# A change to a kernel

A Trainium2 kernel in raw Bass. Each change is traced through the code before it is run; then its result is given, and at the end why.

## The inputs

The reference program's inputs, by name, type and shape:

~~~text
L0_attn_X: float32 [2, 2048, 512]
L0_attn_ln_g: float32 [512]
L0_attn_ln_b: float32 [512]
L0_attn_Wq: float32 [512, 512]
L0_attn_bq: float32 [512]
L0_attn_Wk: float32 [512, 512]
L0_attn_bk: float32 [512]
L0_attn_Wv: float32 [512, 512]
L0_attn_bv: float32 [512]
L0_attn_Wo: float32 [512, 512]
L0_attn_bo: float32 [512]
L0_ffn_gate_up_packed: int32 [2816, 64]
L0_ffn_gate_up_scales: float16 [4, 2816]
L0_ffn_down_packed: int32 [512, 176]
L0_ffn_down_scales: float16 [11, 512]
~~~

## The kernel

This version passes the check below. Parts that the changes do not touch are left out, as marked.

~~~python
# ... lines 1 to 7 stand in the diff
U16 = mybir.dt.uint16
ALU = mybir.AluOpType
ACT = mybir.ActivationFunctionType
AX = mybir.AxisListType
B, S, D, H, DH = 2, 2048, 512, 16, 32
T = B * S
I = 1408
IC = I // 128
KC = D // 128
NT = T // 512
# ... lines 18 to 23 stand in the diff
A0 = C0 + 90112
X0 = A0 + 45056
H0 = X0 + 32768
XB0 = H0 + 20480
XR0 = XB0 + 8192
QS0 = A0
KP0 = C0 + 65536
LAG = 9
NE = 4
class Signal:
    def __init__(self, nc, name, step=1):
        self.sem, self.step, self.n, self.turn = nc.alloc_semaphore(name), step, 0, {}
    def up(self, key=None):
        self.n += self.step
        if key is not None:
            self.turn[key] = self.n
        return self.sem, self.step
    def at(self, key):
        return self.sem, self.turn.get(key, 0)
    def now(self):
        return self.sem, self.n
    def mark(self, key):
        self.turn[key] = self.n
class Ring:
# ... lines 48 to 55 left out
    def of(self, key):
        return self.banks[self.place[key] % len(self.banks)]
# ... lines 58 to 60 left out
    def wait_ge(self, sem, value):
        if self.e is not None:
            assert value > 0, sem.name
            if self.seen.get(sem.name, 0) < value:
                self.seen[sem.name] = value
                self.e.wait_ge(sem, value)
    def then_inc(self, sem, value):
        return self
# ... lines 69 to 72 left out
    def activation(self, *a, **k):
        return self.e.activation(*a, **k) if self.e else self
    def tensor_tensor(self, *a, **k):
        return self.e.tensor_tensor(*a, **k) if self.e else self
    def tensor_scalar(self, *a, **k):
        return self.e.tensor_scalar(*a, **k) if self.e else self
    def scalar_tensor_tensor(self, *a, **k):
        return self.e.scalar_tensor_tensor(*a, **k) if self.e else self
# ... lines 81 to 90 left out
    def memset(self, *a, **k):
        return self.e.memset(*a, **k) if self.e else self
# ... lines 93 to 97 left out
        return self.e.dma_start(*a, **k) if self.e else self
class Prog:
    def __init__(self, nc, a):
        self.nc, self.a, self.nuid = nc, a, 0
# ... lines 102 to 108 stand in the diff
        self.b = [bank[0][:, :], bank[1][:, :]] + [pair[i][:, n, :] for i in range(3) for n in range(2)]
        self.signals = []
        self.constants()
# ... lines 112 to 119 left out
    def at(self, shape, dt, off):
        self.nuid += 1
        return self.nc.alloc_sbuf_tensor_at(f"sb{self.nuid}", list(shape), dt, offset=BASE + off)
# ... lines 123 to 126 left out
    def constants(self):
# ... lines 128 to 134 left out
        self.idh = take([128, 128], F16, 256)
# ... lines 136 to 138 left out
        self.ones = take([128, 32], F32, 128)
# ... lines 140 to 146 left out
        self.bias = take([128, 4, 4], F32, 64)
        self.bvb = take([128, 512], F32, 2048)
        self.bob = take([128, 512], F32, 2048)
        self.sg = take([128, 22, 4], F32, 352)
        self.sd = take([128, 4, 11], F32, 176)
        self.junk = take([128, 512], BF16, 1024)
# ... lines 153 to 166 stand in the diff
        self.xr = [self.at([128, 512], F32, XR0 + 2048 * i) for i in range(4)]
        self.marks = self.at([32, 4, 512], F16, H0)
        self.rows = self.at([16, 128], F32, XR0 + 7168)
# ... lines 170 to 174 left out
        self.sc16 = self.at([11, 2816 + 512], F16, A0 + 24576 + 13312)
        self.sc32 = self.at([11, 2816 + 512], F32, A0 + 24576)
    def attention_memory(self):
        self.qs = self.at([128, 4, 2, S], F16, QS0)
        self.ks = self.at([128, 4, 2, S], F16, C0)
        self.v = self.at([128, 16, D], F32, C0 + 32768)
        o = QS0 + 32768
        self.kp = [self.at([128, 4, S], F16, KP0), self.at([128, 4, S], F16, o)]
        self.qp = [self.at([128, 4, S], F16, o + 65536 - 49152 * i) for i in range(2)]
        self.avn = self.qs[:, :, :, :].rearrange("p g a s -> p g (a s)").bitcast(F32)
def rsqrt_dve(e, p, out, x, scale, eps, mult, w, done=None, key=None):
    V = p.V
    v, g, t = w[:, 0, :], w[:, 1, :], w[:, 2, :]
    e.wait_ge(*V.now())
    e.tensor_scalar(v, x, scale / mult ** 2, eps / mult ** 2, ALU.mult, ALU.add).then_inc(*V.up())
    yield
    e.wait_ge(*V.now())
    e.tensor_scalar(t.bitcast(I32), v.bitcast(I32), 1, None, ALU.logical_shift_right).then_inc(*V.up())
    yield
    e.wait_ge(*V.now())
    e.tensor_scalar(g.bitcast(I32), t.bitcast(I32), -1.0, float(0x5F3759DF), ALU.mult, ALU.add).then_inc(*V.up())
    yield
    for n in range(3):
        e.wait_ge(*V.now())
        e.tensor_tensor(t, g, g, ALU.mult).then_inc(*V.up())
        yield
        e.wait_ge(*V.now())
        e.scalar_tensor_tensor(t, t, -0.5, v, ALU.mult, ALU.mult).then_inc(*V.up())
        yield
        e.wait_ge(*V.now())
        e.scalar_tensor_tensor(out if n == 2 else g, t, 1.5, g, ALU.add, ALU.mult).then_inc(
            *(done.up(key) if done and n == 2 else V.up()))
        yield
def norm_dve(e, p, ready, done, key, scale=1.0, eps=1e-5):
    V = p.V
    st, mv, rs, w = p.st, p.mv, p.rs, p.w4
    for tb in range(4):
# ... lines 212 to 214 left out
        e.wait_ge(*V.now())
        e.bn_aggr(mv[:, tb, :], st[:, tb, :]).then_inc(*V.up())
        yield
    yield from rsqrt_dve(e, p, rs[:, :], mv[:, :, 1], scale, eps, 1.0, w)
    e.wait_ge(*V.now())
    for tb in range(4):
        x = p.xb[tb][:, :]
        e.tensor_scalar(x, x, mv[:, tb, 0:1], rs[:, tb:tb + 1], ALU.subtract, ALU.mult).then_inc(*done.up((*key, tb)))
        yield
class Ffn:
    def __init__(self, p, ph):
# ... lines 226 to 242 left out
        self.ring, self.Y = Ring(p.b[0:4]), p.b[4:8]
        if self.deq:
            self.pk_in, self.sc_in, self.vec_in, self.mk_out, self.w_out = (
                p.sign(n + x, 16) for x in ("pk_in", "sc_in", "vec_in", "mk_out", "w_out"))
            self.sc_wide, self.sc_turned, self.sc_kept = (p.sign(n + x) for x in ("sc_wide", "sc_turned", "sc_kept"))
# ... lines 248 to 250 left out
            self.vec_turned, self.vec_kept = p.sign(n + "vec_turned"), p.sign(n + "vec_kept")
        else:
            self.wg_in, self.wd_in = ([p.sign(f"{n}{x}_in{i}", 16) for i in range(IC)] for x in ("wg", "wd"))
        self.plan = list(self.order())
    def order(self):
# ... lines 256 to 264 left out
        for c in range(KC):
# ... lines 266 to 271 left out
        for tt in range(NT):
            first = deq and tt == 0
            slots = self.slots(tt)
            for i in range(IC):
                n = tt * IC + i
                for c in range(KC):
# ... lines 278 to 281 left out
                    if c == 0 and n:
                        yield "h1", n - 1
                    if c == 1 and n:
                        yield "h2", n - 1
# ... lines 286 to 289 left out
                    if first and i + 1 < IC and c < 3:
# ... lines 291 to 336 left out
    def slots(self, tt):
# ... lines 338 to 348 left out
        if tt + 1 < NT:
            first = self.deq and tt == 0
            steps = self.norm_v(tt + 1)
            place(steps[:4], v(6, 7) if first else v(1, 2), (1, 1, 1, 1))
            place(steps[4:], v(8, 9) if first else v(3, 4), (4, 2, 4, 3))
            place(self.norm_a(tt + 1), a(9, 9) if first else a(5, 6), (2, 2) if first else (1, 1, 1, 1))
# ... lines 355 to 373 left out
        tt, i = divmod(n, IC)
# ... lines 375 to 377 left out
def ffn_pe(e, p, f):
    ring = f.ring
    for what, *at in f.plan:
        if what == "scales":
            e.wait_ge(*p.set_signals.at("identity"))
            e.wait_ge(*f.sc_wide.at(1))
            for t in range(22):
                k = e.transpose(p.b[4][:, 4 * t:4 * t + 4], p.sc32[0:4, 128 * t:128 * t + 128], p.idf[0:4, 0:4])
            k.then_inc(*f.sc_turned.up(0))
            for t in range(4):
                k = e.transpose(p.b[5][:, 11 * t:11 * t + 11], p.sc32[0:11, 2816 + 128 * t:2944 + 128 * t],
                                p.idf[0:11, 0:11])
            k.then_inc(*f.sc_turned.up(1))
        elif what == "turn":
            tt, c = at
            bank, before = ring.take(("turn", tt, c))
            if before:
                e.wait_ge(*f.bank_free(before))
            elif f.ph == 1:
                e.wait_ge(*p.out.y_made.at((1, 8 + c)))
# ... lines 398 to 401 left out
        elif what == "weight":
            i, part = divmod(at[0], 3)
            r = at[0] % 2
            bank, before = ring.take(("weight", at[0]))
# ... lines 406 to 415 left out
        elif what == "group":
            tt, i, c, u = at
            bank, before = ring.take(("group", tt, i, c, u))
# ... lines 419 to 425 left out
            w = p.wg[:, IC - 1 - i, c, u, :]
            e.matmul(bank, w, p.x1[tt % 2][:, c, :], start=True, stop=False)
            e.matmul(bank, w, p.x2[tt % 2][:, c, :], start=False, stop=True).then_inc(*f.gu_done.up((tt, i, c, u)))
        elif what == "down":
            n, tb = at
            tt, i = divmod(n, IC)
            h1, h2, y = p.h1[n % 3], p.h2[n % 3], f.Y[tb]
# ... lines 433 to 436 left out
            if i == 0 and tt == 0:
                e.wait_ge(*(f.vec_kept.at(0) if f.deq else p.out.y_made.at((1, 15))))
# ... lines 439 to 442 left out
            e.matmul(y, h1[:, c], p.wd[:, i, 0, :], start=i == 0, stop=False)
            e.matmul(y, h1[:, c], p.wd[:, i, 1, :], start=False, stop=False)
            e.matmul(y, h2[:, c], p.wd[:, i, 0, :], start=False, stop=i == IC - 1).then_inc(*f.down_done.up((n, tb)))
def widen_act(e, p, f, m):
# ... lines 447 to 453 left out
    e.activation(p.w32[m % 2][:, :, :].rearrange("p g (q b) -> p g q b", b=4),
                 p.vv[:, :, o:o + 128].bitcast(F16).rearrange("p b (g q) -> p g q b", g=4), ACT.Copy,
                 scale=16384.0).then_inc(*f.widened.up(m))
def ffn_act(e, p, f, plan):
    for what, *at in plan:
# ... lines 459 to 470 stand in the diff
        elif what == "turn":
            tt, c = at
            e.wait_ge(*f.turned.at((tt, c)))
            if tt >= 2 and c == 0:
                e.wait_ge(*f.gu_done.at((tt - 2, IC - 1, KC - 1, 1)))
            e.activation(p.x1[tt % 2][:, c, :], f.ring.of(("turn", tt, c)), ACT.Copy, scale=XS).then_inc(
# ... lines 477 to 479 left out
        elif what == "weight":
            i, part = divmod(at[0], 3)
            bank = f.ring.of(("weight", at[0]))
            e.wait_ge(*f.w_turned.at(at[0]))
            if part < 2:
                e.activation(p.wg[:, IC - 1 - i, :, part, :], bank.rearrange("p (g o) -> p g o", g=4), ACT.Copy).then_inc(
                    *f.w_kept.up(at[0]))
            else:
                e.activation(p.wd[:, i, 0, :], bank, ACT.Copy).then_inc(*f.w_kept.up(at[0]))
# ... lines 489 to 492 left out
        elif what == "evac":
# ... lines 494 to 497 left out
            s = p.sg[:, IC * u + i, c:c + 1]
            e.wait_ge(*f.gu_done.at((tt, i, c, u)))
            if f.deq:
                e.wait_ge(*f.sc_kept.at(0))
            if c == 0:
# ... lines 503 to 506 left out
                e.activation(p.acc[u][n % 3][:, :], f.ring.of(("group", *at)), ACT.Copy, scale=s).then_inc(
                    *f.ev_act.up((tt, i, c, u)))
            else:
                if n >= 2:
                    e.wait_ge(*f.added.at(n - 2))
                e.activation(p.tmp[n % 2][:, :], f.ring.of(("group", *at)), ACT.Copy, scale=s).then_inc(
# ... lines 513 to 524 left out
        elif what == "h1":
# ... lines 526 to 529 left out
            e.activation(p.h1[n % 3][:, :], p.h[n % 2][:, :], ACT.Copy).then_inc(*f.h1_made.up(n))
        elif what == "down":
            n, tb = at
            tt, i = divmod(n, IC)
            if i == IC - 1:
                e.wait_ge(*f.down_done.at((n, tb)))
                if f.final(tt):
                    e.wait_ge(*f.squared.now())
# ... lines 538 to 542 left out
                e.activation(p.ysb[tb][:, :], f.Y[tb], ACT.Copy).then_inc(*f.y_copied.up((tt, tb)))
        elif what == "apply":
# ... lines 545 to 547 left out
            e.activation(x, x, ACT.Identity, scale=p.rs[:, tb:tb + 1], bias=p.w4[:, 0, tb:tb + 1]).then_inc(
                *f.normed.up((tt, tb)))
        elif what == "last" and at[0] < NT - 1:
# ... lines 551 to 553 left out
            e.activation(y, y, ACT.Copy, scale=p.r4[:, tb:tb + 1]).then_inc(*f.y_scaled.up((tt, tb)))
        elif what == "square" and not f.final(at[0]):
            tt, tb = at
            e.wait_ge(*f.y_copied.at((tt, tb)))
            if f.squared.n:
                e.wait_ge(*f.squared.now())
            e.activation(p.junk[:, :], p.ysb[tb][:, :], ACT.Square, accum_out=p.ss[:, tb:tb + 1]).then_inc(
                *f.squared.up((tt, tb)))
def decode_dve(e, p, f, i):
# ... lines 563 to 568 left out
    for m in range(5):
        if m < 4:
            e.wait_ge(*p.V.now())
# ... lines 572 to 586 left out
def ffn_dve(e, p, f, plan, gens):
    V = p.V
    for what, *at in plan:
        if what == "stat":
# ... lines 591 to 593 left out
            e.wait_ge(*V.now())
# ... lines 595 to 606 left out
        elif what == "turn":
            tt, c = at
            e.wait_ge(*f.x1_made.at((tt, c)))
            if tt >= 2 and c == 0:
                e.wait_ge(*f.gu_done.at((tt - 2, IC - 1, KC - 1, 1)))
            e.scalar_tensor_tensor(p.x2[tt % 2][:, c, :], f.ring.of(("turn", tt, c)), XS, p.x1[tt % 2][:, c, :],
                                   ALU.mult, ALU.subtract).then_inc(*f.x2_made.up((tt, c)))
        elif what == "weight":
            i, part = divmod(at[0], 3)
            if part == 2:
                e.wait_ge(*f.w_kept.at(at[0]))
                e.tensor_tensor(p.wd[:, i, 1, :], f.ring.of(("weight", at[0])), p.wd[:, i, 0, :],
                                ALU.subtract).then_inc(*f.wl_kept.up(i))
        elif what == "vectors":
            e.wait_ge(*f.vec_turned.at(0))
# ... lines 622 to 627 stand in the diff
            if c == 0 or (c == 1 and u == 1):
                continue
            a = p.acc[u][n % 3][:, :]
            e.wait_ge(*f.gu_done.at((tt, i, c, u)))
            if f.deq:
                e.wait_ge(*f.sc_kept.at(0))
            e.wait_ge(*f.acc_ready(n, c, u))
            e.scalar_tensor_tensor(a, f.ring.of(("group", *at)), p.sg[:, IC * u + i, c:c + 1], a, ALU.mult,
                                   ALU.add).then_inc(*f.ev_dve.up((tt, i, c, u)))
# ... lines 637 to 640 left out
        elif what == "silu":
# ... lines 642 to 644 left out
            elif n == NT * IC - 1:
# ... lines 646 to 648 left out
                e.tensor_tensor(p.h[n % 2][:, :], p.sil[n % 2][:, :], p.acc[1][n % 3][:, :], ALU.mult).then_inc(
                    *f.last_h.up(n))
        elif what == "h2" and at[0] == NT * IC - 1:
# ... lines 652 to 654 left out
            e.tensor_tensor(p.h2[n % 3][:, :], p.h[n % 2][:, :], p.h1[n % 3][:, :], ALU.subtract).then_inc(
                *f.last_h2.up(n))
        elif what == "last" and at[0] == NT - 1:
# ... lines 658 to 662 left out
            e.scalar_tensor_tensor(x, f.Y[tb] if f.ph else p.ysb[tb][:, :], p.r4[:, tb:tb + 1], x, ALU.mult, ALU.add).then_inc(
                *f.final_out.up((tt, tb)))
        elif what == "rms":
            tt = at[0]
            if ("r", tt) not in gens:
                e.wait_ge(*f.squared.at((tt, 3)))
                gens["r", tt] = rsqrt_dve(e, p, p.r4[:, :], p.ss[:, :], 1.0 / D, 1e-6, 0.5, p.w5, f.rms_made, tt)
# ... lines 670 to 675 left out
def isd_dve(e, p, f, tt):
    yield from rsqrt_dve(e, p, p.rs[:, :], p.mv[:, :, 1], 1.0, 1e-5, 1.0, p.w4)
    e.wait_ge(*p.V.now())
    e.scalar_tensor_tensor(p.w4[:, 0, :], p.mv[:, :, 0], -1.0, p.rs[:, :], ALU.mult, ALU.mult).then_inc(*f.isd_made.up(tt))
    yield
def gate_dve(e, p, f, n):
# ... lines 682 to 685 left out
    e.tensor_tensor(p.h[n % 2][:, :], p.sil[n % 2][:, :], p.acc[1][n % 3][:, :], ALU.mult).then_inc(*f.h_made.up(n))
def constants_pool(e, p):
    c = p.set_signals
# ... lines 689 to 695 stand in the diff
    e.wait_ge(*c.at("s0"))
    e.affine_select(out=p.mS[:, :], in_=p.mS[:, :], compare_op=ALU.is_ge, fill=NEG, base=0,
                    pattern=[[-1, 128]], channel_multiplier=1).then_inc(*c.up())
# ... lines 699 to 705 left out
    for s in range(2):
        e.wait_ge(*c.now())
# ... lines 708 to 713 left out
def ffn_pool(e, p, f, plan):
    for what, *at in plan:
        if what in ("scaled", "weight"):
            todo = [at[0]] if what == "scaled" else [at[0] + 2] if at[0] + 2 < 3 * IC else []
            for m in todo:
# ... lines 719 to 722 left out
                v = p.vv[:, :, o:o + 128].bitcast(F16).rearrange("p b (g q) -> p g q b", g=4)
                s = p.sd[:, :, i].unsqueeze(2).unsqueeze(3).broadcast_to([128, 4, 32, 4])
                e.wait_ge(p.V.sem, f.decoded.turn.get(i, 0))
                e.wait_ge(*f.sc_kept.at(1))
# ... lines 727 to 729 left out
                for g, key in ((0, (m, "half")), (2, m)):
                    g = slice(g, g + 2)
                    e.tensor_tensor(w[:, g], v[:, g], s[:, g], ALU.mult).then_inc(*f.scaled.up(key))
        elif what == "evac":
            tt, i, c, u = at
            n = tt * IC + i
            if c == 1 and u == 1:
                a = p.acc[1][n % 3][:, :]
                e.wait_ge(*f.ev_act.at((tt, i, 1, 1)))
                for x, key in halves(f, n):
                    e.tensor_tensor(a[:, x], a[:, x], p.tmp[n % 2][:, x], ALU.add).then_inc(*f.added.up(key))
# ... lines 741 to 744 left out
        elif what == "silu":
            n = at[0]
            if not (f.deq and n < IC) and n < NT * IC - 1:
# ... lines 748 to 753 left out
                e.tensor_tensor(p.h[n % 2][:, :], p.sil[n % 2][:, :], p.acc[1][n % 3][:, :], ALU.mult).then_inc(
                    *f.h_made.up(n))
        elif what == "last" and at[0] < NT - 1:
# ... lines 757 to 760 left out
            e.tensor_tensor(x, x, p.ysb[tb][:, :], ALU.add).then_inc(*f.x_out.up((tt, tb)))
        elif what == "h2" and at[0] < NT * IC - 1:
# ... lines 763 to 765 left out
                e.wait_ge(*f.down_done.at((n - 3, 3)))
            for x, key in halves(f, n):
                e.tensor_tensor(p.h2[n % 3][:, x], p.h[n % 2][:, x], p.h1[n % 3][:, x], ALU.subtract).then_inc(
# ... lines 769 to 775 stand in the diff
    if f.ph == 1:
        e.wait_ge(*p.out.stored[tt % 4].at((tt // 4, 3)))
    for tb in range(4):
        e.dma_start(p.xb[tb][:, :], f.src[tt, tb]).then_inc(*f.x_in.up(tt))
def first_sp(e, p, f):
    a = p.a
    ffn_load_sp(e, p, f, 0)
    e.dma_start(p.sc16[0:4, 0:2816], a["L0_ffn_gate_up_scales"]).then_inc(*f.sc_in.up())
    e.dma_start(p.sc16[0:11, 2816:3328], a["L0_ffn_down_scales"]).then_inc(*f.sc_in.up("all"))
# ... lines 785 to 793 left out
    e.dma_start(p.bvb[:, :], a["L0_attn_bv"].partition_broadcast(128)).then_inc(*f.vec_in.up())
# ... lines 795 to 799 left out
def ffn_sp(e, p, f, plan):
    for what, *at in plan:
# ... lines 802 to 825 left out
        elif what == "ahead":
            q = p.qkv
            e.wait_ge(*f.turned.at((NT - 1, KC - 1)))
            q.load_sp(e, 0, 0)
            e.wait_ge(*f.gu_done.at((0, IC - 1, KC - 1, 1)))
            for n in (1, 0, 2):
                q.weight_sp(e, 0, n)
class Qkv:
    def __init__(self, p):
        self.p = p
# ... lines 836 to 849 stand in the diff
                 "q_hi", "q_lo", "v_made")
        (self.normed, self.turned, self.xnt_made, self.xh_made, self.xl_made, self.wh_made, self.wl_made,
         self.proj_done, self.q_wide, self.q_hi, self.q_lo, self.v_made) = (p.sign("q_" + x) for x in names)
        self.src = p.xa.rearrange("(b n t p) d -> b n t p d", b=B, t=4, p=128)
        self.ring = [Ring(p.b[2:8]) for _ in range(B)]
# ... lines 855 to 859 left out
        for tb in range(4):
            e.dma_start(p.xb[tb][:, :], self.src[b, tt, tb]).then_inc(*self.x_in.up((b, tt)))
    def weight_sp(self, e, b, n):
        w = self.p.a["L0_attn_" + ("Wq", "Wk", "Wv")[n]].rearrange("(c p) n -> p c n", p=128)
        e.dma_start(self.raw[b][n][:, :, :], w).then_inc(*self.w_in[n].up(b))
    def norm(self, e, b, tt):
        yield from norm_dve(e, self.p, self.x_in.at((b, tt)), self.normed, (b, tt), 1.0 + 1e-5, 1e-10)
    def order(self, b):
# ... lines 868 to 882 left out
        if b == 0:
            yield from (("split", 2, c) for c in range(KC))
# ... lines 885 to 890 left out
        for tt in range(4):
# ... lines 892 to 903 left out
            if tt < 3:
                for tb in range(4):
                    yield "values", tt, tb
# ... lines 907 to 909 left out
    def bank_free(self, b, key):
# ... lines 911 to 913 left out
        return self.v_made.at((b, *at))
def qkv_project(e, p, b, tt, key, lh, ll, rh, rl):
    q = p.qkv
    bank, before = q.ring[b].take(key)
    if before:
        e.wait_ge(*q.bank_free(b, before))
    for c in range(KC):
# ... lines 921 to 923 left out
        k = e.matmul(bank, ll(c), rh(c), start=False, stop=c == KC - 1)
        if c < KC - 1:
# ... lines 926 to 928 left out
def values_pe(e, p, b, tt, tb):
    q, i, c0 = p.qkv, tt % 2, slice(128 * tb, 128 * tb + 128)
    e.wait_ge(*q.wl_made.at((b, 2, 3)))
    yield from qkv_project(e, p, b, tt, ("values", tt, tb), lambda c: q.xh[i][:, c, c0], lambda c: q.xl[i][:, c, c0],
                           lambda c: q.wh[2][:, c, :], lambda c: q.wl[2][:, c, :])
def features_pe(e, p, b, tt, f, n):
    q, i, fs = p.qkv, tt % 2, slice(128 * f, 128 * f + 128)
    e.wait_ge(*q.wl_made.at((b, n, f)))
    yield from qkv_project(e, p, b, tt, ("features", tt, f, n), lambda c: q.wh[n][:, c, fs],
                           lambda c: q.wl[n][:, c, fs], lambda c: q.xh[i][:, c, :], lambda c: q.xl[i][:, c, :])
def qkv_pe(e, p, b):
    q = p.qkv
    for what, *at in q.order(b):
        if what == "turn":
# ... lines 943 to 946 left out
            elif b == 0:
                e.wait_ge(*p.f[0].ev_dve.at((NT - 1, IC - 1, KC - 1, 1)))
            else:
                e.wait_ge(*p.out.y_made.at((0, 15)))
# ... lines 951 to 954 left out
        elif what == "features":
            tt, f, n = at
            if tt == 0 and f == 0 and n == 1:
                if b == 0:
                    e.wait_ge(*p.f[0].y_copied.at((NT - 1, 3)))
                else:
                    e.wait_ge(*p.out.y_made.at((0, 15)))
            for _ in features_pe(e, p, b, *at):
                pass
        elif what == "values":
            for _ in values_pe(e, p, b, *at):
                pass
def qkv_act(e, p, b):
    q = p.qkv
    for what, *at in q.order(b):
        if what == "turn":
# ... lines 971 to 977 left out
            e.activation(q.xnt[c % 2][:, :], p.b[c % 2], ACT.Identity, scale=p.bias[:, 0, c:c + 1],
                         bias=p.bias[:, 1, c:c + 1]).then_inc(*q.xnt_made.up((b, tt, c)))
        elif what == "split":
            n, f = at
            x = slice(128 * f, 128 * f + 128)
            e.wait_ge(*q.w_in[n].at(b))
            if n == 2 and b:
                for s in p.out.stored[0:2]:
# ... lines 986 to 992 stand in the diff
            features_act(e, p, b, *at)
def features_act(e, p, b, tt, f, n):
    q = p.qkv
    s = (4 * tt + f) * 2 + 1 - n
    e.wait_ge(*q.proj_done.at((b, "features", tt, f, n)))
# ... lines 998 to 1004 stand in the diff
    gens = {}
    for what, *at in q.order(b):
        if what == "turn":
# ... lines 1008 to 1010 left out
            if c == 0 and tt >= 2:
                e.wait_ge(*q.proj_done.at((b, "values", tt - 2, 3)))
# ... lines 1013 to 1017 left out
            e.tensor_copy(q.xh[i][:, c, :], q.xnt[c % 2][:, :]).then_inc(*q.xh_made.up((b, tt, c)))
            e.wait_ge(*q.xh_made.now())
            e.tensor_tensor(q.xl[i][:, c, :], q.xnt[c % 2][:, :], q.xh[i][:, c, :], ALU.subtract).then_inc(
                *q.xl_made.up((b, tt, c)))
        elif what == "split":
# ... lines 1023 to 1030 stand in the diff
            if at[0] not in gens:
                gens[at[0]] = q.norm(e, b, at[0])
            next(gens[at[0]], 0)
        elif what == "features":
            features_dve(e, p, b, *at)
        elif what == "values":
            values_dve(e, p, b, *at)
def features_dve(e, p, b, tt, f, n):
    q = p.qkv
    s = ((4 * tt + f) * 2 + 1 - n) % 2
    e.wait_ge(*q.q_wide.at((b, tt, f, n)))
    if b == 0 and f == 2:
        e.wait_ge(*p.f[0].final_out.at((NT - 1, 0)))
    e.tensor_copy((p.qs, p.ks)[n][:, f, 0, 512 * tt:512 * tt + 512], q.q32[s][:, :]).then_inc(
        *q.q_hi.up((b, tt, f, n)))
# ... lines 1046 to 1053 stand in the diff
        if what == "tail":
            ffn_pool(e, p, p.f[0], at)
        elif what == "features":
            features_pool(e, p, b, *at)
def features_pool(e, p, b, tt, f, n):
# ... lines 1059 to 1062 left out
    e.tensor_tensor(dst[:, f, 1, ts], q.q32[s][:, :], dst[:, f, 0, ts], ALU.subtract).then_inc(
        *q.q_lo.up((b, tt, f, n)))
def qkv_sp(e, p, b):
    q = p.qkv
    for what, *at in q.order(b):
# ... lines 1068 to 1071 left out
        elif what == "stack":
            p.att.stack_sp(e, b, 0, slice(0, 1536), "first")
class Att:
    def __init__(self, p):
# ... lines 1076 to 1078 left out
        o = KP0 + 16384
# ... lines 1080 to 1084 left out
        self.mc = [p.at([128, 4, 32], F16, o + 2688 + 256 * i) for i in range(2)]
# ... lines 1086 to 1089 left out
        names = ("high_made", "max_done", "max_red", "combined", "low_made", "row_done", "row_kept", "sc_done", "exp_done",
                 "av_done", "e_added", "sum_done", "inverted", "normed", "av_kept")
        (self.high_made, self.max_done, self.max_red, self.combined, self.low_made, self.row_done, self.row_kept,
# ... lines 1093 to 1116 left out
    def stack_sp(self, e, b, hg, x=slice(0, S), key="all"):
        p, i = self.p, hg % 2
        if key == "first":
            e.wait_ge(*p.qkv.q_lo.at((b, 2, 0, 0)))
            e.wait_ge(*p.qkv.proj_done.at((b, "values", 2, 3)))
            e.wait_ge(*p.qkv.turned.at((b, 3, 3)))
        elif hg < 2:
            e.wait_ge(*p.qkv.q_lo.at((b, 3, hg, 0)))
            if hg == 1:
                e.wait_ge(*p.qkv.proj_done.at((b, "values", 3, 3)))
        else:
            e.wait_ge(*self.exp_done.at((b, self.last_step(hg - 2), 3)))
        for j in range(4):
            rows = slice(32 * j, 32 * j + 32)
            for r, (wk, wq) in enumerate(((0, 0), (1, 0), (0, 1))):
                at, s = slice(32 * r, 32 * r + 32), self.early if key == "first" else self.stacked[i][j]
# ... lines 1133 to 1161 left out
    def order(self, b):
# ... lines 1163 to 1168 left out
        def unit():
# ... lines 1170 to 1172 left out
            for ev in got[0]:
                if ev[0] == "rows":
                    rowed.add(ev[1:])
# ... lines 1176 to 1194 left out
        for tb in range(4):
# ... lines 1196 to 1198 left out
        first = spent[0]
# ... lines 1200 to 1227 left out
        after = out[out.index(("rows", 3, 3)):]
# ... lines 1229 to 1237 left out
class MaxRing:
    def __init__(self, p):
        self.banks, self.took, self.place, self.prev, self.at = [p.b[0], p.b[1]], [], {}, {}, -1
# ... lines 1241 to 1252 left out
    def of(self, key):
        return (self.banks + [self.third])[self.place[key]]
def att_bank_free(p, b, key):
    return p.att.max_red.at((b, *key[1:])) if key[0] == "max" else p.att.row_kept.at((b, *key[1:]))
def att_pe(e, p, b):
    t, q = p.att, p.qkv
    ring, AV, RS = t.mring[b], p.b[6], p.b[7]
    values = {}
    for what, *at in t.plan[b]:
# ... lines 1262 to 1273 left out
        elif what == "max":
# ... lines 1275 to 1281 left out
            elif ring.place["max", *at] < 2:
                e.wait_ge(*q.xnt_made.at((b, 3, 2 + ring.place["max", *at])))
            else:
                e.wait_ge(*q.v_made.at((b, 3, 3)))
# ... lines 1286 to 1293 left out
        elif what == "rows":
# ... lines 1295 to 1299 left out
            e.wait_ge(*t.low_made.at((b, hg, qt)))
# ... lines 1301 to 1304 left out
        elif what == "score":
# ... lines 1306 to 1315 left out
            else:
                e.wait_ge(*q.v_made.at((b, 3, 3)))
# ... lines 1318 to 1326 left out
        elif what == "weigh":
# ... lines 1328 to 1332 left out
            elif n == 0:
                e.wait_ge(*q.q_wide.at((b, 3, 3, 0)))
                e.wait_ge(*q.v_made.at((b, 3, 3)))
# ... lines 1336 to 1352 left out
def att_act(e, p, b):
# ... lines 1354 to 1357 left out
    for i in range(2):
        e.activation(t.mc[i][:, :, :], p.mS[:, :].rearrange("p (a b) -> p a b", a=4), ACT.Copy, scale=0.0).then_inc(
            *t.high_made.up((b, "none", i)))
    for what, *at in t.plan[b]:
# ... lines 1362 to 1365 left out
        elif what == "rows":
# ... lines 1367 to 1372 left out
            e.activation(p.qp[hg % 2][96:128, 0, 512 * qt:512 * qt + 512], t.mring[b].of(("rows", hg, qt))[96:128, :],
                         ACT.Copy).then_inc(*t.row_kept.up((b, hg, qt)))
        elif what == "combine":
# ... lines 1376 to 1382 left out
            e.activation(t.mc[g][:, :, 0:4], t.nm[g][:, :, :], ACT.Copy).then_inc(*t.high_made.up((b, hg, qt)))
        elif what == "score":
# ... lines 1385 to 1393 left out
            else:
                e.wait_ge(*p.qkv.proj_done.at((b, "values", 3, 3)))
            e.activation(t.E[place][:, j, off:512], p.b[r][:, off:512], ACT.Exp).then_inc(
                *t.exp_done.up((b, n, j)))
        elif what == "weigh":
            n = at[0]
            hg, qt, kt = t.steps[n]
            if kt == 4 * qt + 3:
# ... lines 1402 to 1404 left out
                e.activation(p.avn[:, hg, 512 * qt:512 * qt + 512], p.b[6], ACT.Copy).then_inc(
# ... lines 1406 to 1410 left out
def att_dve(e, p, b):
    t = p.att
    for what, *at in t.plan[b]:
        if what == "feature_part":
            f, n, c = at
            if c == KC - 1:
# ... lines 1417 to 1420 left out
        elif what == "max":
# ... lines 1422 to 1424 left out
            x = t.mring[b].of(("max", *at))[:, 0:many * w].rearrange("p (j k) -> p j k", j=many)
            e.wait_ge(*t.max_done.at((b, *at)))
            e.reduce_max(t.pm[g][:, 4 * qb + j0:4 * qb + j0 + many, ck], x, AX.X).then_inc(*t.max_red.up((b, *at)))
        elif what == "combine":
# ... lines 1429 to 1431 left out
            e.wait_ge(*t.max_red.now())
            if 4 * hg + qt >= 2:
                e.wait_ge(*t.low_made.at((b, *divmod(4 * hg + qt - 2, 4))))
            e.reduce_max(nm, t.pm[g][:, :, 0:qt + 1], AX.X, negate=True).then_inc(*t.combined.up((b, hg, qt)))
        elif what == "low":
# ... lines 1437 to 1439 left out
            e.tensor_tensor(t.mc[g][:, :, 4:8], t.nm[g][:, :, :], t.mc[g][:, :, 0:4], ALU.subtract).then_inc(
                *t.low_made.up((b, hg, qt)))
# ... lines 1442 to 1448 left out
def invert_dve(e, p, b, hg, qt, c):
    t, V = p.att, p.V
    if c == 0:
        e.wait_ge(*t.sum_done.at((b, 40 * hg + (4, 12, 24, 40)[qt] - 1)))
        e.wait_ge(*V.now())
# ... lines 1454 to 1464 left out
def add_steps(e, p, b, n, made, many=2):
    t, off = p.att, p.att.offset(n)
    for h in range(4 // many):
# ... lines 1468 to 1471 left out
        e.tensor_tensor(x, x, t.E[t.place(n)[0]][:, c, off:512], ALU.add).then_inc(*made.up((b, n, h)))
def att_pool(e, p, b):
    t = p.att
    for what, *at in t.plan[b]:
        if what == "feature_part":
            f, n, c = at
            if c == KC - 1:
# ... lines 1479 to 1483 left out
        elif what == "level":
# ... lines 1485 to 1488 left out
            e.tensor_tensor(x, x, t.rec[:, :], ALU.mult).then_inc(*t.normed.up((b, hg, qt)))
        elif what == "wo_split":
            out_wo_pool(e, p, b, at[0])
        elif what == "av_split":
            out_split_low(e, p, b, *at, p.out.low_made)
def att_sp(e, p, b):
    t = p.att
    for what, *at in t.plan[b]:
        if what == "stack":
            t.stack_sp(e, b, at[0], slice(0 if at[0] else 1536, S))
        elif what == "rows":
# ... lines 1500 to 1503 left out
            if s.n:
                e.wait_ge(*s.now())
# ... lines 1506 to 1508 left out
        elif what == "wo":
            for j in range(4):
                e.wait_ge(*t.stacked[1][j].at((b, 3)))
            e.dma_start(p.out.wraw[:, :, :], p.a["L0_attn_Wo"].rearrange("(c p) n -> p c n", p=128)).then_inc(
                *p.out.w_in.up(b))
class Out:
    def __init__(self, p):
# ... lines 1516 to 1524 stand in the diff
        self.x_in = [p.sign(f"o_x_in{q}", 16) for q in range(4)]
        self.stored = [p.sign(f"o_stored{q}", 16) for q in range(4)]
        (self.wh_made, self.low_made, self.ah_made, self.al_made, self.biased, self.done, self.y_made) = (
            p.sign("o_" + x) for x in ("wh_made", "low_made", "ah_made", "al_made", "biased", "done", "y_made"))
        self.src = p.xa.rearrange("(b n t p) d -> b n t p d", b=B, t=4, p=128)
        self.dst = p.xc.rearrange("(b n t p) d -> b n t p d", b=B, t=4, p=128)
    def beside(self, b):
        return [0, 0, 0] + [2] * 12 + [99]
# ... lines 1533 to 1543 stand in the diff
    if q >= 2:
        e.wait_ge(*o.done.at((b, 4 * (q - 2) + 3)))
    elif q == 1:
        e.wait_ge(*p.att.exp_done.at((b, 159, 3)))
    else:
        e.wait_ge(*p.att.exp_done.at((b, p.att.last_step(2), 3)))
    e.activation(o.ah[q % 2][:, c, :], p.avn[:, c, 512 * q:512 * q + 512], ACT.Copy).then_inc(*o.ah_made.up((b, q, c)))
def out_split_low(e, p, b, q, c, made):
    o = p.out
    e.wait_ge(*o.ah_made.at((b, q, c)))
    e.tensor_tensor(o.al[q % 2][:, c, :], p.avn[:, c, 512 * q:512 * q + 512], o.ah[q % 2][:, c, :],
                    ALU.subtract).then_inc(*made.up((b, q, c)))
def out_pe(e, p, b):
    o, t = p.out, p.att
    for n in range(16):
        q, tb = divmod(n, 4)
        i, c0 = q % 2, slice(128 * tb, 128 * tb + 128)
        if n >= 8:
            e.wait_ge(*o.y_made.at((b, n - 8)))
# ... lines 1563 to 1568 left out
        for c in range(KC):
            e.wait_ge(*(o.al_made if q else o.low_made).at((b, q, c)))
            e.wait_ge(*o.low_made.at((b, "w", c)))
            e.matmul(p.b[n % 8], o.ah[i][:, c, c0], o.wh[:, c, :], start=c == 0, stop=False)
            e.matmul(p.b[n % 8], o.ah[i][:, c, c0], o.wl[:, c, :], start=False, stop=False)
            k = e.matmul(p.b[n % 8], o.al[i][:, c, c0], o.wh[:, c, :], start=False, stop=c == KC - 1)
        k.then_inc(*o.done.up((b, n)))
def out_act(e, p, b):
    for n in range(0, 12, 4):
        for c in range(KC):
            out_split_act(e, p, b, n // 4 + 1, c)
    if b:
        e.wait_ge(*p.f[0].squared.at((NT - 1, 3)))
        e.activation(p.ss[:, :], p.ss[:, :], ACT.Silu, scale=0.0).then_inc(*p.f[1].squared.up("table"))
def out_dve(e, p, b):
    o = p.out
    beside = p.qkv.norm(e, 1, 0) if b == 0 else norm_dve(e, p, p.f[1].x_in.at(0), p.f[1].normed, (0,))
    for n in range(16):
        q, tb = divmod(n, 4)
        if tb == 0 and q < 3:
            for c in range(KC):
                out_split_low(e, p, b, q + 1, c, o.al_made)
# ... lines 1591 to 1597 stand in the diff
    o = p.out
    for n in range(16):
        x = o.xr[b][n][:, :]
        e.wait_ge(*o.x_in[n // 4].at(b))
        e.tensor_tensor(x, x, p.bob[:, :], ALU.add).then_inc(*o.biased.up((b, n)))
def out_sp(e, p, b):
# ... lines 1604 to 1611 left out
        for tb in range(4):
# ... lines 1613 to 1615 left out
        e.dma_start(o.xr[b][n][:, :], o.src[b, n // 4, n % 4]).then_inc(*o.x_in[n // 4].up(b))
    e.wait_ge(*o.low_made.at((b, "w", 3)))
    if b == 0:
        for n in (1, 0, 2):
            p.qkv.weight_sp(e, 1, n)
    else:
        e.wait_ge(*p.f[0].w_out.at("all"))
    first = [x for i in range(IC) for x in ((i, 0), (i, 1)) if x[0] < IC - 1 and (x[1] == 0 or i < 5)]
    first += [(9, 1), (10, 1)]
    for n in range(16):
        if b == 1:
            for i, u in first[2 * n:2 * n + 2]:
                load_piece_sp(e, p, f, i, u)
            if n == 12:
                e.wait_ge(*o.done.at((1, 11)))
                for i in range(5, 9):
                    load_piece_sp(e, p, f, i, 1)
        e.wait_ge(*o.y_made.at((b, n)))
        e.dma_start(o.dst[b, n // 4, n % 4], o.xr[b][n][:, :]).then_inc(*o.stored[n // 4].up((b, 3)))
    if b == 1:
        load_piece_sp(e, p, f, IC - 1, 0)
def load_piece_sp(e, p, f, i, u):
    s, d = weight_pieces(p, i)[u]
    e.dma_start(s, d).then_inc(*(f.wg_in, f.wd_in)[u][i].up(0))
def tensor_program(e, p):
    ffn_pe(e, p, p.f[0])
    for b in range(B):
        qkv_pe(e, p, b)
# ... lines 1644 to 1679 left out
    for engine in (tensor_program, vector_program, scalar_program, gpsimd_program, sync_program):
# ... lines 1681 to 1702 left out
def kernel(**inputs):
# ... lines 1704 to 1708 left out
    for name in _INS:
        x = np.ascontiguousarray(inputs[name])
        arrays[name] = x
        a[name] = nc.dram_tensor(name, x.shape, mybir.dt.from_np(x.dtype), kind="ExternalInput").ap()
    a["out"] = nc.dram_tensor("out", (B, S, D), F32, kind="ExternalOutput").ap()
# ... lines 1714 to 1716 left out
~~~

## The check

Each version is built for the chip and then run in the instruction-level simulator with its race detector on. The run must end, and the outputs must be finite and agree with the reference within bounds. A version can fail by a data race, a semaphore race, a deadlock, NaN or inf, wrong values, a read of memory that it has not written, or a refusal by the build. The simulator fills memory that was never written with NaN and refuses most reads of bytes that still belong to an earlier tile.

## Change 1, to the kernel above

~~~diff
--- before.py
+++ after.py
@@ -1,7 +1,6 @@
 import concourse.bass as bass
 import concourse.mybir as mybir
 F32 = mybir.dt.float32
-F32R = mybir.dt.float32r
 F16 = mybir.dt.float16
 BF16 = mybir.dt.bfloat16
 I32 = mybir.dt.int32
@@ -18,6 +17,8 @@
 SC = float(1.0 / (32.0 ** 0.5))
 NEG = -1.0e30
 XS = 256.0
+HS = 256.0
+PS = 64.0
 BASE = 16512
 C0 = 7936
 WD0 = C0 + 45056
@@ -102,7 +103,7 @@
         self.xa = nc.dram_tensor("xa", [T, D], F32).ap()
         self.xc = nc.dram_tensor("xc", [T, D], F32).ap()
         self.dg = nc.dram_tensor("dg", [IC, 128, 1024], F16).ap()
-        self.dd = nc.dram_tensor("dd", [IC, 128, 2 * D], F32).ap()
+        self.dd = nc.dram_tensor("dd", [IC, 128, 2 * D], F16).ap()
         self.dk = nc.dram_tensor("dk", [32, 4 * S], F16).ap()
         bank = [nc.alloc_psum_tensor(f"ps{i}", [128, 512], F32) for i in range(2)]
         pair = [nc.alloc_psum_tensor(f"pp{i}", [128, 2, 512], F32) for i in range(3)]
@@ -153,14 +154,14 @@
         assert o <= C0
     def ffn_memory(self):
         self.wg = self.at([128, IC, KC, 2, 128], F16, C0 + 22528)
-        self.wd = self.at([128, IC, 2, D], F32R, WD0)
+        self.wd = self.at([128, IC, 2, D], F16, WD0)
         self.x1 = [self.at([128, KC, 512], F16, X0 + 8192 * i) for i in range(2)]
         self.x2 = [self.at([128, KC, 512], F16, X0 + 8192 * i + 4096) for i in range(2)]
         self.acc = [[self.at([128, 512], F32, A0 + 6144 * u + 2048 * i) for i in range(3)] for u in range(2)]
         self.tmp = [self.at([128, 512], F32, A0 + 12288 + 2048 * i) for i in range(2)]
         self.ysb = [self.at([128, 512], F32, A0 + 16384 + 2048 * i) for i in range(4)]
-        self.h1 = [self.at([128, 512], F32R, H0 + 2048 * i) for i in range(3)]
-        self.h2 = [self.at([128, 512], F32R, H0 + 6144 + 2048 * i) for i in range(3)]
+        self.h1 = [self.at([128, 512], F16, H0 + 2048 * i) for i in range(3)]
+        self.h2 = [self.at([128, 512], F16, H0 + 6144 + 2048 * i) for i in range(3)]
         self.sil = [self.at([128, 512], F32, H0 + 12288 + 2048 * i) for i in range(2)]
         self.h = [self.at([128, 512], F32, H0 + 16384 + 2048 * i) for i in range(2)]
         self.xb = [self.at([128, 512], F32, XB0 + 2048 * i) for i in range(4)]
@@ -459,12 +460,13 @@
         if what == "scales":
             e.wait_ge(*f.sc_in.at("all"))
             e.activation(p.sc32[0:4, 0:2816], p.sc16[0:4, 0:2816], ACT.Copy).then_inc(*f.sc_wide.up(0))
-            e.activation(p.sc32[0:11, 2816:3328], p.sc16[0:11, 2816:3328], ACT.Copy, scale=16384.0).then_inc(
+            e.activation(p.sc32[0:11, 2816:3328], p.sc16[0:11, 2816:3328], ACT.Copy, scale=16384.0 * HS).then_inc(
                 *f.sc_wide.up(1))
             e.wait_ge(*f.sc_turned.at(0))
-            e.activation(p.sg[:, :, :].rearrange("p a b -> p (a b)"), p.b[4][:, 0:88], ACT.Copy,
-                         scale=1.0 / XS).then_inc(
-                *f.sc_kept.up(0))
+            e.activation(p.sg[:, 0:IC, :].rearrange("p a b -> p (a b)"), p.b[4][:, 0:44], ACT.Copy,
+                         scale=1.0 / XS).then_inc(*f.sc_kept.up("gate"))
+            e.activation(p.sg[:, IC:2 * IC, :].rearrange("p a b -> p (a b)"), p.b[4][:, 44:88], ACT.Copy,
+                         scale=1.0 / (XS * HS)).then_inc(*f.sc_kept.up(0))
             e.wait_ge(*f.sc_turned.at(1))
             e.activation(p.sd[:, :, :].rearrange("p a b -> p (a b)"), p.b[5][:, 0:44], ACT.Copy).then_inc(
                 *f.sc_kept.up(1))
@@ -622,6 +624,7 @@
             e.tensor_copy(p.bias[:, :, :].rearrange("p a b -> p (a b)"), p.b[7][:, 0:16]).then_inc(*f.vec_kept.up(0))
             e.wait_ge(*f.vec_kept.now())
             e.tensor_scalar(p.bias[:, 2, :], p.bias[:, 2, :], SC, None, ALU.mult).then_inc(*f.vec_kept.up(1))
+            e.tensor_scalar(p.bias[:, 0:2, :], p.bias[:, 0:2, :], PS, None, ALU.mult).then_inc(*f.vec_kept.up(2))
         elif what == "evac":
             tt, i, c, u = at
             n = tt * IC + i
@@ -689,7 +692,7 @@
     e.memset(p.idf[:, :], 0.0).then_inc(*c.up("i0"))
     e.memset(p.mS[:, :], 0.0).then_inc(*c.up("s0"))
     e.memset(p.mT[:, :], 0.0).then_inc(*c.up("t0"))
-    e.memset(p.ones[:, :], 1.0).then_inc(*c.up())
+    e.memset(p.ones[:, :], 1.0 / PS).then_inc(*c.up())
     e.wait_ge(*c.at("i0"))
     e.affine_select(out=p.idf[:, :], in_=p.idf[:, :], compare_op=ALU.not_equal, fill=1.0, base=0,
                     pattern=[[-1, 128]], channel_multiplier=1).then_inc(*c.up("identity"))
@@ -769,7 +772,7 @@
                     *f.h2_made.up(key))
 def weight_pieces(p, i):
     return ((p.wg[:, IC - 1 - i, :, :, :].rearrange("p a b c -> p (a b c)"), p.dg[i]),
-            (p.wd[:, i, :, :].rearrange("p a b -> p (a b)").bitcast(F32), p.dd[i]))
+            (p.wd[:, i, :, :].rearrange("p a b -> p (a b)"), p.dd[i]))
 def ffn_load_sp(e, p, f, tt):
     if tt >= 1:
         e.wait_ge(*f.turned.at((tt - 1, KC - 1)))
@@ -836,14 +839,14 @@
         self.raw = [[p.at([128, KC, D], F32, o) for o in raw]
                     for raw in ((A0 + 24576, A0 + 32768, A0 + 65536), (C0 + 24576, C0, XR0))]
         o = QS0 + 32768
-        self.wh = [p.at([128, KC, D], F32R, o + 16384 * i) for i in range(3)]
-        self.wl = [p.at([128, KC, D], F32R, o + 16384 * i + 8192) for i in range(3)]
+        self.wh = [p.at([128, KC, D], F16, o + 16384 * i) for i in range(3)]
+        self.wl = [p.at([128, KC, D], F16, o + 16384 * i + 8192) for i in range(3)]
         self.wh[2], self.wl[2] = self.wl[2], self.wh[2]
         self.xnt = [p.at([128, 512], F32, KP0 + 16384 + 2048 * i) for i in range(2)]
         self.q32 = [p.at([128, 512], F32, KP0 + 20480 + 2048 * i) for i in range(2)]
         xo = [KP0, o + 49152]
-        self.xh = [p.at([128, KC, 512], F32R, xo[i]) for i in range(2)]
-        self.xl = [p.at([128, KC, 512], F32R, xo[i] + 8192) for i in range(2)]
+        self.xh = [p.at([128, KC, 512], F16, xo[i]) for i in range(2)]
+        self.xl = [p.at([128, KC, 512], F16, xo[i] + 8192) for i in range(2)]
         self.x_in = p.sign("q_x_in", 16)
         self.w_in = [p.sign(f"q_w_in{n}", 16) for n in range(3)]
         names = ("normed", "turned", "xnt_made", "xh_made", "xl_made", "wh_made", "wl_made", "proj_done", "q_wide",
@@ -986,7 +989,7 @@
                     e.wait_ge(*s.at((0, 3)))
             if n == 0:
                 e.wait_ge(*q.wl_made.at((b, 1, f)))
-            e.activation(q.wh[n][:, :, x], q.raw[b][n][:, :, x], ACT.Copy).then_inc(*q.wh_made.up((b, n, f)))
+            e.activation(q.wh[n][:, :, x], q.raw[b][n][:, :, x], ACT.Copy, scale=PS).then_inc(*q.wh_made.up((b, n, f)))
         elif what == "tail":
             ffn_act(e, p, p.f[0], at)
         elif what == "features":
@@ -998,7 +1001,7 @@
     if s >= 2:
         e.wait_ge(*q.q_lo.at((b, *divmod(s // 2 - 1, 4), n)))
     e.activation(q.q32[s % 2][:, :], q.ring[b].of(("features", tt, f, n)), ACT.Identity,
-                 scale=SC if n == 0 else 1.0, bias=p.bias[:, 2 + n, f:f + 1]).then_inc(
+                 scale=(SC if n == 0 else 1.0) / PS ** 2, bias=p.bias[:, 2 + n, f:f + 1]).then_inc(
         *q.q_wide.up((b, tt, f, n)))
 def qkv_dve(e, p, b):
     q = p.qkv
@@ -1023,8 +1026,8 @@
             n, f = at
             x = slice(128 * f, 128 * f + 128)
             e.wait_ge(*q.wh_made.at((b, n, f)))
-            e.tensor_tensor(q.wl[n][:, :, x], q.raw[b][n][:, :, x], q.wh[n][:, :, x], ALU.subtract).then_inc(
-                *q.wl_made.up((b, n, f)))
+            e.scalar_tensor_tensor(q.wl[n][:, :, x], q.raw[b][n][:, :, x], PS, q.wh[n][:, :, x], ALU.mult,
+                                   ALU.subtract).then_inc(*q.wl_made.up((b, n, f)))
         elif what == "tail":
             ffn_dve(e, p, p.f[0], at, gens)
         elif what == "norm":
@@ -1046,8 +1049,8 @@
 def values_dve(e, p, b, tt, tb):
     q = p.qkv
     e.wait_ge(*q.proj_done.at((b, "values", tt, tb)))
-    e.tensor_tensor(p.v[:, 4 * tt + tb, :], q.ring[b].of(("values", tt, tb)), p.bvb[:, :], ALU.add).then_inc(
-        *q.v_made.up((b, tt, tb)))
+    e.scalar_tensor_tensor(p.v[:, 4 * tt + tb, :], q.ring[b].of(("values", tt, tb)), 1.0 / PS ** 2, p.bvb[:, :], ALU.mult,
+                           ALU.add).then_inc(*q.v_made.up((b, tt, tb)))
 def qkv_pool(e, p, b):
     q = p.qkv
     for what, *at in q.order(b):
@@ -1516,9 +1519,9 @@
         self.p = p
         o = QS0 + 32768
         self.wraw = p.at([128, KC, D], F32, C0)
-        self.wh, self.wl = (p.at([128, KC, D], F32R, C0 + 8192 + 8192 * i) for i in range(2))
-        self.ah = [p.at([128, KC, 512], F32R, x) for x in (KP0, o)]
-        self.al = [p.at([128, KC, 512], F32R, x + 8192) for x in (KP0, o)]
+        self.wh, self.wl = (p.at([128, KC, D], F16, C0 + 8192 + 8192 * i) for i in range(2))
+        self.ah = [p.at([128, KC, 512], F16, x) for x in (KP0, o)]
+        self.al = [p.at([128, KC, 512], F16, x + 8192) for x in (KP0, o)]
         self.xr = [[p.at([128, 512], F32, (o + 32768 if i < 12 or b == 0 else XR0 - 24576) + 2048 * i)
                     for i in range(16)] for b in range(B)]
         self.w_in = p.sign("o_w_in", 16)
@@ -1533,11 +1536,12 @@
 def out_wo_act(e, p, b, c):
     o = p.out
     e.wait_ge(*o.w_in.at(b))
-    e.activation(o.wh[:, c, :], o.wraw[:, c, :], ACT.Copy).then_inc(*o.wh_made.up((b, c)))
+    e.activation(o.wh[:, c, :], o.wraw[:, c, :], ACT.Copy, scale=PS).then_inc(*o.wh_made.up((b, c)))
 def out_wo_pool(e, p, b, c):
     o = p.out
     e.wait_ge(*o.wh_made.at((b, c)))
-    e.tensor_tensor(o.wl[:, c, :], o.wraw[:, c, :], o.wh[:, c, :], ALU.subtract).then_inc(*o.low_made.up((b, "w", c)))
+    e.scalar_tensor_tensor(o.wl[:, c, :], o.wraw[:, c, :], PS, o.wh[:, c, :], ALU.mult, ALU.subtract).then_inc(
+        *o.low_made.up((b, "w", c)))
 def out_split_act(e, p, b, q, c):
     o = p.out
     e.wait_ge(*p.att.normed.at((b, c, q)))
@@ -1591,7 +1595,7 @@
         x = o.xr[b][n][:, :]
         e.wait_ge(*o.done.at((b, n)))
         e.wait_ge(*o.biased.at((b, n)))
-        e.tensor_tensor(x, p.b[n % 8], x, ALU.add).then_inc(*o.y_made.up((b, n)))
+        e.scalar_tensor_tensor(x, p.b[n % 8], 1.0 / PS ** 2, x, ALU.mult, ALU.add).then_inc(*o.y_made.up((b, n)))
         for _ in range(o.beside(b)[n]):
             next(beside, 0)
 def out_pool(e, p, b):
~~~

### Trace

1. The hunks in order.
 - `F32R` goes; `HS = 256.0` and `PS = 64.0` arrive.
 - DRAM `dd` becomes F16.
 - `wd`, `h1`, `h2` become F16 at the same offsets.
 - `scales`: the down scale gains HS, and the `sg` copy splits into two, with a new `sc_kept` key "gate".
 - `vectors`: one new `tensor_scalar` on `bias[:, 0:2]`, key 2 of `vec_kept`.
 - `ones` becomes 1/PS.
 - `weight_pieces` loses a bitcast.
 - Qkv `wh/wl/xh/xl` become F16; the weight split is scaled by PS; q, k and v evacuations are scaled by 1/PS².
 - Out `wh/wl/ah/al` become F16; the Wo split gains PS, its low part moves to `scalar_tensor_tensor` on GpSimd; the final add gains 1/PS².

2. Name check. Is `F32R` still used in a printed line? Its uses were `wd`, `h1`, `h2`, the Qkv four and the Out four, and all are replaced. `v` and `ones` are F32, while `kp`, `qs` and `x1` are F16. The declaration of `t.E` is left out, so nothing is concluded about it.

3. Space and overlap. `wd` spans 11·2·512·2 = 22528 bytes per partition instead of 45056, from the same WD0. `h1[i]` covers 1024 bytes of a 2048-byte pitch. `wh[i]` and `wl[i]` take 4·512·2 = 4096 bytes of 8192 each. `xh`/`xl` and `ah`/`al` likewise fill half of their 8192. Every range lies inside its old range, so no new pair of tiles overlaps. Reads and writes use the same handles, so no half is read unwritten: `wd[:, i, 0]` is written on ACT and `wd[:, i, 1]` on DVE, both under the new type.

4. `dd` path. `p.wd[:, i, :, :].rearrange("p a b -> p (a b)")` is [128, 1024] F16, and `p.dd[i]` is [128, 1024] F16. Does the removed bitcast leave a dtype mismatch, which the DMA page of the Trainium skill allows only from GpSimd? Source and destination are both F16, so there is no cast. `load_piece_sp` uses the same pair in phase 1.

5. Matmul operands. Down: `h1`/`h2` F16 against `wd` F16. Projections: `xh`/`xl` F16 against `wh`/`wl` F16. Out: `ah`/`al` against `wh`/`wl`, all F16. The outputs are unchanged [128, 512] F32 banks with the same `start`/`stop`, so each group still fits one 2 KiB bank and accumulates in FP32.

6. `sc_kept` counts. Formerly key 0 gave 1 and key 1 gave 2. Now "gate" = 1, 0 = 2, 1 = 3. Could a reader of `sg[:, 11 + i]` pass on 1? The evacuations wait on `f.sc_kept.at(0)`, value 2, behind both copies on ACT, which the PSUM page gives as a strict FIFO. GpSimd waits on `at(1)` = 3 for `sd`. The key lookup moves every value with the change. Shapes: `sg[:, 0:11, :]` flattens to 44, matching `b[4][:, 0:44]`; `11:22` matches `44:88`. The index `IC * u + i` puts u = 1 in the second half.

7. FFN algebra. Gate acc is scaled s/XS, so silu sees the true value. Up acc is scaled s/(XS·HS) in the ACT `evac` and the DVE `evac` alike, because both read `sg`; `tmp` uses the same `s`. Hence h becomes h/256. `sd` carries 16384·256·scale, so the bank for part 2 holds 256·w, and `wd0 + wd1` holds it as two F16 parts. Product: h·w, as before; the rms eps stays right. Phase 1 keeps the same `sg` and reloads the scaled `wd`.

8. F16 range in the FFN. Does 256·w overflow 65504? A 4-bit weight of magnitude 8 would need a scale near 32. For h/256, overflow would need |h| above 16 million. At the low end, F16 spacing is 2^-24, so the high and low pair keeps an absolute error near 3e-8 on h/256, which is about 8e-6 on h. That is small against ordinary h. Input magnitudes are not printed, so this remains a likelihood.

9. `vectors`. `tensor_copy` writes `bias` (key 0, value 1); `wait_ge(*f.vec_kept.now())` waits for 1; the scaling of `bias[:, 2]` gives 2, and the new one on `bias[:, 0:2]` gives 3. Does the new one need the second's completion? Slot 2 and slots 0 to 1 are disjoint, and both read what value 1 guarantees. PE waits on `at(0)` = 1, as before; the increments come from one in-order engine, so value 1 still means the copy.

10. Can ACT read `bias[:, 0]` before it is scaled? `q.xnt` on ACT reads it after the last FFN tiles of phase 0. The turn reads banks transposed from `q.normed`, a DVE product issued far later than `vectors`. DVE is a strict FIFO per the PSUM page, and `norm_dve` itself waits on DVE semaphores. The old scaling of slot 2 is read in `features_act` by a chain of the same kind: `proj_done` follows `xh_made` from DVE. The direct wait for the turn lies in lines left out; the chain shown through DVE is enough.

11. Projection algebra. `xnt` = PS·(x·gamma + beta), since scale and bias are both times 64. `wh` = F16(64w); `wl = raw·PS − wh`. Bank = 4096·xw. q: `SC / PS**2` with `bias[:, 2]` already times SC; k: `1/PS**2` with unscaled bias slot 3. v: bank/4096 + `bvb`. Each agrees with the old values. Range: 64 times a normalised value is a few hundred, far from 65504.

12. `ones` = 1/64. The constant is F32, so 1/64 is exact. The row sum becomes sum/64, the inverse 64/sum, and `avn` after `level` is 64·av. `ah` and `al` split that; Wo is split as 64·Wo; the bank is 4096·(av·Wo); `out_dve` multiplies by 1/4096 and adds x plus `bob`. Does some other reader of `ones` break? No printed line reads it, and readers in omitted lines cannot be checked; the factor needed by Out fits exactly one use, the row sum.

13. Legality of new instructions. Final add: `p.b[n % 8]` is the only PSUM tensor and x is SBUF, within the one-PSUM-input rule. Values: the same with `bvb`. `wl` on DVE: both SBUF inputs start at partition 0. `out_wo_pool` runs on GpSimd with `wraw`, `wh`, `wl`, all SBUF, so no PSUM is touched. Whether GpSimd takes the two-operator form is not stated; the Trainium skill does not say. The wrapper exposes `scalar_tensor_tensor` to every engine, and nothing printed refuses it.

14. Waits around replaced instructions. The Wo low part still waits on `wh_made.at((b, c))`; `wraw` was loaded before, since `out_wo_act` waits on `w_in` ahead of `wh_made`. `y_made`, `v_made`, `wl_made` and `q_wide` keep their keys and counts. No wait was removed.

15. Weighing. The scales cancel in all three places, counts move with their keys, and the memory footprints only shrink. The riskiest new access is the unwaited-looking read of the rescaled `bias[:, 0:2]` on ACT, closed by `q.normed` being a later product of the same in-order DVE. Residual risks are GpSimd's acceptance of the fused form and F16 precision. The forecast is a pass.

Verdict before the run: it passes the check (chance of passing: 81 in 100).

### Result

The version was refused by the build.

~~~text
ValueError: I-33375: Engine Pool is invalid for TensorScalarPtr instruction. Must be DVE. A scalar_tensor_tensor runs only on the Vector engine (DVE), and the compiler refuses the program. Use nc.vector.scalar_tensor_tensor
  line 1670, in gpsimd_program: att_pool(e, p, b)
  line 1494, in att_pool: out_wo_pool(e, p, b, at[0])
  line 1543, in out_wo_pool: e.scalar_tensor_tensor(o.wl[:, c, :], o.wraw[:, c, :], PS, o.wh[:, c, :], ALU.mult, ALU.subtract).then_inc(
  line 81, in scalar_tensor_tensor: return self.e.scalar_tensor_tensor(*a, **k) if self.e else self
~~~

## Trying a fix

The message says that `scalar_tensor_tensor`, built as TensorScalarPtr, is refused on engine Pool and must run on DVE. `gpsimd_program` calls `att_pool`, whose "wo_split" calls `out_wo_pool`. Change 1 replaced the plain subtraction there with the fused form, to compute `wraw` times `PS` minus `wh`. Step 13 left this acceptance open and let it pass. A repair has to give GpSimd an operand that already holds 64 times Wo, so that `tensor_tensor` suffices. ACT can scale `wraw[:, c, :]` in place before it makes `wh`; 64 is a power of two, so the scaling costs no rounding. Moving the operation to DVE would instead need a place in the plan and a new owner for its `low_made` increment. The other printed fused operations of the change are in DVE functions.

~~~diff
--- before.py
+++ after.py
@@ -1537,10 +1537,11 @@
     o = p.out
     e.wait_ge(*o.w_in.at(b))
-    e.activation(o.wh[:, c, :], o.wraw[:, c, :], ACT.Copy, scale=PS).then_inc(*o.wh_made.up((b, c)))
+    e.activation(o.wraw[:, c, :], o.wraw[:, c, :], ACT.Copy, scale=PS).then_inc(*o.wh_made.up())
+    e.wait_ge(*o.wh_made.now())
+    e.activation(o.wh[:, c, :], o.wraw[:, c, :], ACT.Copy).then_inc(*o.wh_made.up((b, c)))
 def out_wo_pool(e, p, b, c):
     o = p.out
     e.wait_ge(*o.wh_made.at((b, c)))
-    e.scalar_tensor_tensor(o.wl[:, c, :], o.wraw[:, c, :], PS, o.wh[:, c, :], ALU.mult, ALU.subtract).then_inc(
-        *o.low_made.up((b, "w", c)))
+    e.tensor_tensor(o.wl[:, c, :], o.wraw[:, c, :], o.wh[:, c, :], ALU.subtract).then_inc(*o.low_made.up((b, "w", c)))
 def out_split_act(e, p, b, q, c):
     o = p.out
~~~

GpSimd is back to `tensor_tensor`, which it ran before. ACT waits for its own scaling before reading it, and GpSimd's wait on `wh_made.at((b, c))` covers both ACT operations. The extra increments move the keyed values with them, and later loads over `wraw` already wait for `low_made`. The new risks are a left-out line that counts `wh_made` directly, and a second fault that the build error hid, likely in a left-out reader of the changed types or scales. A pass is more likely. Chance of passing: 84 in 100.

The patched version failed with a data race.

~~~text
RaceCondition: Single-core race (core 0)
READ(sb74_122) without proper synchronization with prior op WRITE(sb79_127) which is Activation instruction #660, but this READ is only synchronized with Activation instructions through #659.
Prior Instruction I-27142 : ACT Activation wait:S[q_wl_made]>=3 out=[dt.float16@sb79_127_set+128:[[2048, 128], [512, 4], [1, 128]]] in=[dt.float32@sb73_121_set+128:[[2048, 128], [512, 4], [1, 128]], 0, 64, 0] func=ActivationFunctionType.Copy  update:S[q_wh_made]++1
Current Instruction I-27143 : ACT Activation out=[dt.float16@sb80_128_set+256:[[2048, 128], [512, 4], [1, 128]]] in=[dt.float32@sb74_122_set+256:[[2048, 128], [512, 4], [1, 128]], 0, 64, 0] func=ActivationFunctionType.Copy  update:S[q_wh_made]++1
~~~

### A second try, on top of the first

The run shows that the build's refusal is gone and a race that it hid now shows. ACT I-27142 writes `sb79`, `wh[0]`, and I-27143 reads `sb74`, `raw[0][1]`. Both start at A0 + 32768. Under F32R, slice f of `wh[0]` covered exactly slice f of `raw[0][1]`, already consumed at `wl_made`. Halving the element size moves `wh[0]` slices onto raw columns not yet read. `wl[2]` on `raw[0][2]`, at A0 + 65536, has the same slip. Each needs bytes outside raw: the freed upper halves of `wl[0]` and `wh[2]` (o + 12288, o + 45056) keep the old lifetimes. Halved `wd` also moves piece (10, 1) to C0 + 65536, where `ah[0]` lives; the DMA issued at n = 8 must follow `done` (1, 11). Step 3 missed all three.

~~~diff
--- before.py
+++ after.py
@@ -840,7 +840,6 @@
                     for raw in ((A0 + 24576, A0 + 32768, A0 + 65536), (C0 + 24576, C0, XR0))]
         o = QS0 + 32768
-        self.wh = [p.at([128, KC, D], F16, o + 16384 * i) for i in range(3)]
-        self.wl = [p.at([128, KC, D], F16, o + 16384 * i + 8192) for i in range(3)]
-        self.wh[2], self.wl[2] = self.wl[2], self.wh[2]
+        self.wh = [p.at([128, KC, D], F16, o + x) for x in (12288, 16384, 40960)]
+        self.wl = [p.at([128, KC, D], F16, o + x) for x in (8192, 24576, 45056)]
         self.xnt = [p.at([128, 512], F32, KP0 + 16384 + 2048 * i) for i in range(2)]
         self.q32 = [p.at([128, 512], F32, KP0 + 20480 + 2048 * i) for i in range(2)]
@@ -1627,5 +1626,5 @@
         e.wait_ge(*p.f[0].w_out.at("all"))
     first = [x for i in range(IC) for x in ((i, 0), (i, 1)) if x[0] < IC - 1 and (x[1] == 0 or i < 5)]
-    first += [(9, 1), (10, 1)]
+    first += [(9, 1)]
     for n in range(16):
         if b == 1:
@@ -1634,5 +1633,5 @@
             if n == 12:
                 e.wait_ge(*o.done.at((1, 11)))
-                for i in range(5, 9):
+                for i in (5, 6, 7, 8, 10):
                     load_piece_sp(e, p, f, i, 1)
         e.wait_ge(*o.y_made.at((b, n)))
~~~

No float16 weight half now shares a byte with the raw weights of batch 0, and each lies in bytes that the old tiles used for the same weight. The last `wd` piece is loaded once `ah[0]` has been read. The risks are waits in left-out lines that were fitted to the old layout, such as those for `x1[0]` under the new `wh[0]`, and further tiles over the shrunken `wd`. The printed chains cover those found, so a pass is somewhat more likely than not. Chance of passing: 72 in 100.

The patched version passed the check.

The run confirms that the refusal and the reported race are gone; the patched version was not run on a chip. It cures the fault for the check and keeps F16 and its scales. It gives up the early load of `wd` piece (10, 1), which now follows `done` (1, 11). The moves of `wl[2]` and of that load had no run of their own, so their need rests on the byte arithmetic.

## Why change 1 failed

Two rules decide the case. The first comes from the build's message: "A scalar_tensor_tensor runs only on the Vector engine (DVE)". Before the change the Wo split used `tensor_tensor` on Pool, which is allowed there.

The second is that where two tiles share bytes slice by slice, each write may touch only bytes whose last read is ordered before it. Equal element size and layout gave this here with one wait per slice. `wh[0]` lay on `raw[0][1]` and `wl[2]` on `raw[0][2]`. With four-byte elements on both sides, a written slice covered only the raw slice that had just been used, and the wait on `wl_made.at((b, 1, f))` was enough for `wh[0]`. With F16 on one side, row c of the weight starts at byte 1024·c, while row c of raw starts at 2048·c. So slice f = 1 of `wh[0]`, row 1, fills bytes 1280 to 1536, which are columns 320 to 384 of raw row 0. They belong to slice f = 2, which the split still has to read.

The same holds in time for `wd`: its pieces are reloaded in an order fitted to their old addresses, where piece 10 lay above `ah[0]`.

On a chip. The build refuses this version, so no program exists and nothing reaches a chip.

The trace in hindsight. Step 13 met the first deciding line and closed it with "The wrapper exposes `scalar_tensor_tensor` to every engine, and nothing printed refuses it." The wrapper only forwards to whatever engine it holds, so exposure says nothing of legality. The printed code carried a hint: every `scalar_tensor_tensor` visible before the change stands in DVE code (`rsqrt_dve`, `ffn_dve`, `isd_dve`), while the printed Pool arithmetic uses `tensor_tensor`. That pattern is a warning rather than proof, but it called for a lower chance than 81.

Step 3 showed that "no new pair of tiles overlaps", which holds for whole tiles. It did not ask which pairs already overlapped, nor whether their slices still met in a safe order. Step 15 repeated this as "the memory footprints only shrink" and ranked the `bias[:, 0:2]` read as the riskiest. The patched version keeps that read unchanged and passes.

Step 10 rests partly on issue order: a later DVE product shows the earlier write complete only through the waits, which are partly left out.

To carry over. When a change replaces `tensor_tensor` by `scalar_tensor_tensor`, find which engine program calls the function: Pool is refused this form and only DVE takes it. A wrapper that forwards a method for every engine is no evidence of legality. When a change alters the element size of a tile, recompute the bytes of each slice of every tile that already shares memory with another, and check each wait against those bytes: even a smaller tile can land on bytes that are not yet read.
